# A change to a kernel

A Trainium2 kernel in raw Bass. Each change is traced through the code before it is run; then its result is given, and at the end why.

## The inputs

From the reference program:

~~~python
kernel_name = 'mk_perceiver_d2_seqx_r2_265d1f'
~~~

The reference program's inputs, by name, type and shape:

~~~text
x: float32 [16, 64, 512]
ctx_1024: float32 [16, 512, 512]
mask_1xSxS2_ff0: float32 [1, 64, 512]
mask_1x1xSxS2_fk1: float32 [1, 1, 64, 512]
L0_xattn_kernel_q: float32 [512, 512]
L0_xattn_bias_q: float32 [512]
L0_xattn_kernel_k: float32 [512, 512]
L0_xattn_bias_k: float32 [512]
L0_xattn_kernel_v: float32 [512, 512]
L0_xattn_bias_v: float32 [512]
L0_attn_conv_w: float32 [512, 4]
L0_attn_Wq: float32 [512, 256]
L0_attn_Wkg: float32 [512, 256]
L0_attn_Wv: float32 [512, 512]
L0_attn_Wg: float32 [512, 512]
L0_attn_bg: float32 [512]
L0_attn_Wout: float32 [512, 512]
L0_attn_aug_balance: float32 [256]
L0_ffn_weight: float32 [512, 512]
L0_ffn_bias: float32 [512]
L1_xattn_Wq: float32 [512, 512]
L1_xattn_bq: float32 [512]
L1_xattn_Wk: float32 [512, 512]
L1_xattn_bk: float32 [512]
L1_xattn_Wv: float32 [512, 512]
L1_xattn_bv: float32 [512]
L1_xattn_Wo: float32 [512, 512]
L1_xattn_bo: float32 [512]
L1_attn_Wq: float32 [512, 512]
L1_attn_bq: float32 [512]
L1_attn_Wk: float32 [512, 512]
L1_attn_bk: float32 [512]
L1_attn_Wv: float32 [512, 512]
L1_attn_bv: float32 [512]
L1_ffn_wi: float32 [2048, 512]
L1_ffn_bi: float32 [2048]
L1_ffn_wo: float32 [512, 2048]
L1_ffn_bo: float32 [512]
L1_ffn_lora_A: float32 [8, 16, 512]
L1_ffn_lora_B: float32 [8, 2048, 16]
L1_ffn_gate_w: float32 [8, 512]
L1_ffn_gate_b: float32 [8]
~~~

## The kernel

This version passes the check below. Parts that the changes do not touch are left out, as marked.

~~~python
from contextlib import ExitStack
import concourse.bass as bass
from concourse import mybir
F32 = mybir.dt.float32
F32R = mybir.dt.float32r
I32 = mybir.dt.int32
ALU = mybir.AluOpType
ACT = mybir.ActivationFunctionType
AX = mybir.AxisListType
P = 128
NI, NP, D = 16, 64, 512
NK = 512
C = D // P
KT = NK // P
ROWS = NI * NP
G = ROWS // P
PG = NP // G
N2 = ROWS // 512
EPS = 1e-5
GH, GDK, GDV = 16, 16, 32
GATE_NORM = 16.0
DECAY_CLAMP = 43.0
XH, XD = 16, 32
XPAIRS = XH // 2
FF, E, R = 2048, 8, 16
FT = FF // P
def after(engine, *ticks):
    for sem, value in ticks:
        engine.wait_ge(sem, value)
class Count:
    def __init__(self, sem, amount=1):
        self.sem, self.amount, self.n = sem, amount, 0
    def mark(self, ins):
        ins.then_inc(self.sem, self.amount)
        self.n += 1
        return (self.sem, self.n * self.amount)
    def now(self):
        return (self.sem, self.n * self.amount)
class Steps:
    def __init__(self, sem, per, first=0):
        self.sem, self.per, self.first = sem, per, first
    def mark(self, ins):
        ins.then_inc(self.sem, 1)
    def at(self, i, j=None):
        return (self.sem, i * self.per + self.first + (self.per if j is None else j))
def build(nc, a, out):
    ctx = ExitStack()
    names = [0]
    def sem(name):
        return ctx.enter_context(nc.semaphore(name))
    def sb(stack, name, shape, dt=F32):
        return stack.enter_context(nc.sbuf_tensor(name, shape, dt))
    pe, dve, act, pool, sp = nc.tensor, nc.vector, nc.scalar, nc.gpsimd, nc.sync
    with ctx:
        bank = ctx.enter_context(nc.psum_tensor("bank", [P, 8, 512], F32))
        X = sb(ctx, "X", [P, G, D])
        XT = sb(ctx, "XT", [P, C, ROWS])
        W = sb(ctx, "W", [P, 7, C, D])
# ... lines 59 to 62 left out
        def open_spare(tag):
            spare["stack"] = ExitStack()
            spare["W"] = sb(spare["stack"], f"W_{tag}", [P, 2, C, D])
        def slot(n):
            return W[:, n, :, :] if n < 7 else spare["W"][:, n - 7, :, :]
        open_spare("early")
        tpe, tdve, tact, tpool = (Count(sem(n)) for n in ("pe_done", "dve_done", "act_done", "pool_done"))
        def load(dst, src, name, engine=None):
            s = Count(sem(f"ld_{name}"), 16)
            return s.mark((engine or sp).dma_start(dst, src))
        def chain(count, engine, ins):
            t = count.mark(ins)
            after(engine, t)
            return t
        def v(ins):
            return chain(tdve, dve, ins)
# ... lines 79 to 82 left out
        def wload(n, name, dram=None, chunks=C, cols=D, lo=0):
            src = a[name] if dram is None else dram
            return load(slot(n)[:, 0:chunks, lo:lo + cols], src.rearrange("(c p) n -> p c n", p=P), f"{name}")
        s_vec = Count(sem("ld_vec"), 16)
        col = {}
        at = 0
# ... lines 89 to 95 left out
        def pcol(name, c):
            return vecT[:, col[name] + c:col[name] + c + 1]
        w_q0 = wload(0, "L0_xattn_kernel_q")
        w_k0 = wload(1, "L0_xattn_kernel_k")
        w_v0 = wload(2, "L0_xattn_kernel_v")
        chain(tpool, pool, pool.memset(ident[:], 0.0))
        id_ok = chain(tpool, pool, pool.affine_select(
            out=ident[:], in_=ident[:], compare_op=ALU.not_equal, fill=1.0, base=0,
            pattern=[[-1, P]], channel_multiplier=1))
# ... lines 105 to 108 left out
        def transpose_weight(src, dst, free_bank, scale=1.0):
            done = None
            for c in range(C):
                b = free_bank + c % 2
                if c >= 2:
                    after(pe, evac[c - 2])
                else:
                    evac = []
                for o in range(C):
# ... lines 118 to 122 left out
        def batch_of(T, i, n=1):
            return T.rearrange("f c (g i p) -> f c g i p", g=G, i=NI)[:, :, :, i, :]
        def layer_norm_T(stack, tag, order, x_ready, xn, quantise=None):
# ... lines 126 to 128 left out
            half = sb(stack, f"{tag}_half", [P, G])
            expo = tpool.mark(pool.memset(half[:], -0.5))
            after(dve, x_ready)
            for g in range(G):
# ... lines 133 to 138 left out
            after(pool, t, expo)
            t = tpool.mark(pool.tensor_tensor(rstd[:], rstd[:], half[:], ALU.pow))
            after(dve, t)
            normed = []
# ... lines 143 to 148 left out
            for g in range(G):
# ... lines 150 to 156 left out
                if order == "tile":
                    dst = XT[:, :, g * P:(g + 1) * P]
                    src = bank[:, b, :].rearrange("f (c r) -> f c r", c=C)
                else:
                    dst = XT[:].rearrange("f c (i p) -> f c i p", i=NI)[:, :, :, g * PG:(g + 1) * PG]
                    src = bank[:, b, :].rearrange("f (c i p) -> f c i p", c=C, i=NI)
                if g % 2:
                    after(act, t)
                    turned.append(tact.mark(act.copy(dst, src)))
                else:
                    after(dve, t)
                    turned.append(tdve.mark(dve.tensor_copy(dst, src)))
# ... lines 169 to 199 left out
        def bias_rows(stack, name, ready):
            row = sb(stack, f"row_{name}", [P, D])
            t = load(row[:], a[name].rearrange("(o n) -> o n", o=1).to_broadcast([P, D]), f"row_{name}")
            after(pool, t, *ready)
            for g in range(G):
                last = tpool.mark(pool.tensor_tensor(X[:, g, :], X[:, g, :], row[:], ALU.add))
            return last
        def l0_cross_attention():
            ph = ExitStack()
            with ph:
                raw = sb(ph, "raw", [P, 2, 2, KT, D])
                ctxT = sb(ph, "ctxT", [P, 2, C, NK])
                qT = sb(ph, "qT", [P, C, ROWS])
                q2T = sb(ph, "q2T", [P, C, ROWS])
# ... lines 214 to 218 left out
                def load_pair(j, u, step):
                    sp.dma_start(raw[:, u, :, :, :].rearrange("p b k f -> p (b k) f"),
                                 a["ctx_1024"].rearrange("(j b) (k p) f -> j p (b k) f", b=2, p=P)[j]
                                 ).then_inc(raw_s[u], 16)
# ... lines 223 to 234 left out
                    def take_q(m, n, psum, t, u):
                        dst = qT[:, m, n * 512:(n + 1) * 512]
                        after(dve, t)
                        return tdve.mark(dve.tensor_scalar(dst, psum, pcol("L0_xattn_bias_q", m), None, ALU.add))
                    q_ok = project_T(W[:, 0, :, :], XT, C, take_q, (w_q0, *xt_ok))
                    def take_q2(m, n, psum, t, u):
                        after(act, t)
                        return tact.mark(act.mul(q2T[:, m, n * 512:(n + 1) * 512], psum, -scale))
# ... lines 243 to 252 left out
                z = sb(ph, "z", [P, 2, NK])
                pT = sb(ph, "pT", [P, 2, KT, P])
                o = sb(ph, "o", [P, 2, D])
                qs = sb(ph, "qs", [P, 2, C, P])
# ... lines 257 to 261 left out
                staged = Steps(sem("a_staged"), 1)
                score = Steps(sem("a_score"), 1)
                masked = Steps(sem("a_masked"), 1)
                lowest = Steps(sem("a_lowest"), 1)
# ... lines 266 to 274 left out
                def turn_context(j, u, step, first=False):
                    after(pe, (raw_s[u], step * 16 + 16))
                    for r in range(8):
                        b, c = r // C, r % C
                        if not (first and r < 4):
                            after(pe, (ring_v if r % 2 == 0 else ring_a).at(j, (r - 4) // 2 + 1))
                        for k in range(KT):
                            ins = pe.transpose(bank[:, r % 4, k * P:(k + 1) * P],
                                               raw[:, u, b, k, c * P:(c + 1) * P], ident[:])
                        ring.mark(ins)
                        if r % 2 == 0:
                            after(dve, ring.at(j, r + 1))
                            ring_v.mark(dve.tensor_copy(ctxT[:, b, c, :], bank[:, r % 4, :]))
                        else:
                            after(act, ring.at(j, r + 1))
                            ring_a.mark(act.copy(ctxT[:, b, c, :], bank[:, r % 4, :]))
                def stage_q(j, u):
                    ring_q = pool.tensor_copy(qs[:, u, :, :], q2T[:, :, bass.ds(j * P, P)])
                    staged.mark(ring_q)
                def pair(j, u, step, more, load_more):
                    after(pe, ring_v.at(j), ring_a.at(j), staged.at(j))
                    for b in range(2):
                        for c in range(C):
                            ins = pe.matmul(bank[b * NP:(b + 1) * NP, 4, :], qs[:, u, c, b * NP:(b + 1) * NP],
                                            ctxT[:, b, c, :], start=(c == 0), stop=(c == C - 1))
                    score.mark(ins)
                    after(dve, score.at(j))
                    masked.mark(dve.scalar_tensor_tensor(out=z[:, u, :], in0=bank[:, 4, :], scalar=cneg[:, bass.ds(j, 1)],
                                                         in1=mask[:], op0=ALU.add, op1=ALU.add))
                    after(dve, masked.at(j))
                    lowest.mark(dve.tensor_reduce(low[:, u:u + 1], z[:, u, :], AX.X, ALU.min))
                    after(act, lowest.at(j))
                    expd.mark(act.activation(z[:, u, :], z[:, u, :], ACT.Exp, bias=low[:, u:u + 1], scale=-1.0,
                                             accum_out=total[:, u:u + 1]))
                    if more:
                        turn_context(j + 1, 1 - u, step + u)
                        after(pool, score.at(j))
                        stage_q(j + 1, 1 - u)
                    after(dve, expd.at(j))
# ... lines 314 to 316 left out
                    after(pe, normed.at(j))
                    for k in range(KT):
                        ins = pe.transpose(bank[:, 5, k * P:(k + 1) * P], z[:, u, k * P:(k + 1) * P], ident[:])
                    ptd.mark(ins)
                    after(act, ptd.at(j))
                    ptc.mark(act.copy(pT[:, u, :, :], bank[:, 5, :].rearrange("p (k r) -> p k r", k=KT)))
                    after(pe, ptc.at(j))
                    for b in range(2):
                        for k in range(KT):
                            ins = pe.matmul(bank[b * NP:(b + 1) * NP, 6, :], pT[:, u, k, b * NP:(b + 1) * NP],
                                            raw[:, u, b, k, :], start=(k == 0), stop=(k == KT - 1))
                    av.mark(ins)
                    if load_more:
# ... lines 330 to 350 left out
        def l0_gated_attention():
            ph = ExitStack()
            with ph:
# ... lines 354 to 359 left out
                V = sb(ph, "V", [P, G, D])
# ... lines 361 to 369 left out
                bg_in = load(bg[:], a["L0_attn_bg"].rearrange("(o n) -> o n", o=1).to_broadcast([P, D]), "bg", act)
                p_ = lambda ins: chain(tpool, pool, ins)
                p_(pool.memset(hmask[:], 1.0))
                p_(pool.memset(half[:], -0.5))
# ... lines 374 to 398 left out
                def take_qk(m, n, psum, t, u):
                    eng, cnt, cp = (dve, tdve, dve.tensor_copy) if u % 2 else (act, tact, act.copy)
                    after(eng, t)
                    return cnt.mark(cp(XT[:, m, n * 512:(n + 1) * 512], psum))
                qk_ok = project_T(W[:, 4, :, :], xb, 4, take_qk, (w_qk, w_kg, xb_ok))
                qk_ok = (qk_ok[-1], qk_ok[-2])
                flat = lambda ap: ap.rearrange("p c n -> p (c n)")
                b1, b2, b3 = (W[:, s, :, :].rearrange("p c n -> p (c n)") for s in range(3))
                def gate_chain():
# ... lines 408 to 411 left out
                    after(act, t)
                    a_ = lambda ins: chain(tact, act, ins)
                    a_(act.activation(b1, b1, ACT.Exp))
                    yield t
                    t = a_(act.activation(b1, b1, ACT.Ln, bias=1.0))
# ... lines 417 to 421 left out
                    after(act, t)
                    t = a_(act.activation(b2, flat(gt), ACT.Exp, scale=1.0 / GATE_NORM))
                    yield t
                    after(dve, t)
# ... lines 426 to 439 left out
                    after(act, t)
                    a_(act.activation(b1, flat(gt), ACT.Exp, scale=1.0 / GATE_NORM))
                    yield t
                    t = a_(act.activation(b3, flat(gt), ACT.Exp, scale=-1.0 / GATE_NORM))
                    yield t
                    after(dve, t)
# ... lines 446 to 456 left out
                for g in range(G):
                    for which in range(2):
# ... lines 459 to 467 left out
                        if which == 0:
                            after(act, t)
                            taken.append(tact.mark(act.copy(V[:, g, :], bank[:, b, :])))
                        else:
                            after(dve, t)
                            taken.append(tdve.mark(dve.tensor_tensor(sg[:, g, :], bank[:, b, :], bg[:], ALU.add)))
# ... lines 474 to 490 left out
                mom = sb(ph, "mom", [P, 2, GH])
                heads = lambda ap: ap.rearrange("p (h d) -> p h d", h=GH)
                over = lambda ap: ap.unsqueeze(2).broadcast_to([P, GH, GDV])
                stage = Steps(sem("b_stage"), 6)
                amm = Steps(sem("b_amm"), 5)
# ... lines 496 to 510 left out
                def stage_group(g):
                    g0 = bass.ds(g, 1)
                    if not (isinstance(g, int) and g == 0):
                        after(pool, amm.at(g - 1))
                    stage.mark(pool.tensor_copy(Ks[:].unsqueeze(2), Kd[:, :, g0, :]))
                    stage.mark(pool.tensor_copy(qks[:].unsqueeze(2), qk[:, :, g0, :]))
                    for q4 in range(4):
                        stage.mark(pool.tensor_tensor(
                            Qm[:, 4 * q4:4 * q4 + 4, :],
                            Qd[:, q4 // 2, g0, :].broadcast_to([P, 4, P]),
                            hmask[:, 4 * (q4 % 2):4 * (q4 % 2) + 4].unsqueeze(2).broadcast_to([P, 4, P]), ALU.mult))
# ... lines 522 to 543 left out
                def attend(g):
# ... lines 545 to 551 left out
                    after(dve, omm.at(g), sig.at(g))
                    def d_(j, ins):
                        chn.mark(ins)
                        after(dve, chn.at(g, j))
                    for own in range(4):
                        cut = lambda ap: ap.rearrange("p (q h d) -> p q h d", q=4, h=4)[:, :, own, :]
                        col0 = own * P + own * GDV
                        d_(1 + own, dve.tensor_tensor(cut(o[:]), bank[:, 0:4, col0:col0 + GDV], cut(wv[:]), ALU.add))
                    d_(5, dve.tensor_reduce(mom[:, 0, :], heads(o[:]), AX.X, ALU.add))
                    d_(6, dve.tensor_scalar(mom[:, 0, :], mom[:, 0, :], 1.0 / GDV, None, ALU.mult))
                    d_(7, dve.tensor_tensor(heads(o[:]), heads(o[:]), over(mom[:, 0, :]), ALU.subtract))
                    after(act, chn.at(g, 7))
                    sqr.mark(act.activation(sq[:], o[:], ACT.Square))
                    after(dve, sqr.at(g))
                    d_(8, dve.tensor_reduce(mom[:, 1, :], heads(sq[:]), AX.X, ALU.add))
                    d_(9, dve.tensor_scalar(mom[:, 1, :], mom[:, 1, :], 1.0 / GDV, EPS, ALU.mult, ALU.add))
                    after(pool, chn.at(g, 9))
                    rst.mark(pool.tensor_tensor(mom[:, 1, :], mom[:, 1, :], half[:], ALU.pow))
                    ynm.mark(dve.tensor_tensor(o[:], o[:], sg[:, bass.ds(g, 1), :].rearrange("p o d -> p (o d)"), ALU.mult))
                    after(dve, ynm.at(g, 1), rst.at(g))
                    ynm.mark(dve.tensor_tensor(heads(o[:]), heads(o[:]), over(mom[:, 1, :]), ALU.mult))
                def project(g):
                    after(pe, ynm.at(g))
                    for c in range(C):
                        ins = pe.transpose(bank[:, 6, c * P:(c + 1) * P], o[:, c * P:(c + 1) * P], ident[:])
                    ytm.mark(ins)
                    after(act, ytm.at(g))
                    ytc.mark(act.copy(yT[:], bank[:, 6, :].rearrange("f (c r) -> f c r", c=C)))
                    after(pe, ytc.at(g))
                    for c in range(C):
                        ins = pe.matmul(bank[:, 7, :], yT[:, c, :], slot(7)[:, c, :], start=(c == 0), stop=(c == C - 1))
                    prj.mark(ins)
                    after(dve, prj.at(g))
                    xg = X[:, bass.ds(g, 1), :].rearrange("p o d -> p (o d)")
                    xad.mark(dve.tensor_tensor(xg, xg, bank[:, 7, :], ALU.add))
                def group(g, more):
                    mix(g)
                    if more:
                        stage_group(g + 1)
                    if not (isinstance(g, int) and g == 0):
                        project(g - 1)
                    attend(g)
                stage_group(0)
                group(0, True)
                with nc.Fori(1, G - 1) as g:
                    group(g, True)
                group(G - 1, False)
                project(G - 1)
                return xad.at(G - 1)
        FP6_MAX, Q_EPS = 7.5, 1e-30
        MAGIC = 1.5 * 2.0 ** 23 / 8
        def quantise(src, scratch, amax, inv, ready):
            n = src.shape[1]
            blocks = src.rearrange("p g (b k) -> p (g b) k", k=32)
            nb = n * (D // 32)
            wide = lambda ap: ap.unsqueeze(2).broadcast_to([P, nb, 32])
            eb = scratch.rearrange("p (b k) -> p b k", k=32)
            flat_s = src.rearrange("p g d -> p (g d)")
            after(dve, *ready)
            v(dve.tensor_reduce(amax, blocks, AX.X, ALU.max, apply_absolute_value=True))
            v(dve.tensor_scalar(amax, amax, 1.0 / FP6_MAX, Q_EPS, ALU.mult, ALU.max))
            v(dve.reciprocal(inv, amax))
            v(dve.tensor_tensor(blocks, blocks, wide(inv), ALU.mult))
            v(dve.tensor_scalar(scratch.bitcast(I32), flat_s.bitcast(I32), 0x7F800000, None, ALU.bitwise_and))
            v(dve.tensor_scalar(scratch, scratch, 1.0, MAGIC, ALU.max, ALU.mult))
            v(dve.scalar_tensor_tensor(out=flat_s, in0=flat_s, scalar=-2.0 ** -21, in1=scratch, op0=ALU.add, op1=ALU.add))
            v(dve.tensor_tensor(flat_s, flat_s, scratch, ALU.subtract))
            return v(dve.tensor_tensor(blocks, blocks, wide(amax), ALU.mult))
        def l0_quantised_linear():
            ph = ExitStack()
            with ph:
                w_raw = wload(8, "L0_ffn_weight")
                xn = sb(ph, "xn3", [P, G, D])
                wdT = sb(ph, "wdT", [P, C, D])
                scratch = sb(ph, "qscratch", [P, 4 * D])
                amax = sb(ph, "amax", [P, 4 * D // 32])
                inv = sb(ph, "inv", [P, 4 * D // 32])
                for s, name in enumerate(("L1_xattn_Wq", "L1_xattn_Wk", "L1_xattn_Wv", "L1_xattn_Wo")):
                    w_x[name] = wload(s, name)
                wq_ok = quantise(slot(8), scratch[:], amax[:], inv[:], (w_raw,))
                after(pe, wq_ok)
                wd_ok, _ = transpose_weight(slot(8), wdT, 4)
                def q_rows(x, normed):
                    first = quantise(x[:, 0:4, :], scratch[:], amax[:], inv[:], (normed[3],))
                    second = quantise(x[:, 4:8, :], scratch[:], amax[:], inv[:], (normed[7],))
                    return [first] * 4 + [second] * 4
                xt_ok = layer_norm_T(ph, "n3", "tile", tdve.now(), xn, q_rows)
                b_ok = bias_rows(ph, "L0_ffn_bias", (xt_ok[2],))
                return add_rows(wdT, XT, (*xt_ok, wd_ok), b_ok)
        w_x = {}
        def l1_cross_attention():
            ph = ExitStack()
            with ph:
                raw = slot(4)
                PR = W[:, 5:7, :, :].rearrange("p s c n -> p (s c) n")
                qT = W[:, 1:3, :, :].rearrange("p s c n -> p (s c n)").rearrange("p (c n) -> p c n", c=C)
                Wkv = sb(ph, "Wkv", [P, 2, 2, C, D], F32R)
                ctxT = sb(ph, "ctxT4", [P, 2, C, NK], F32R)
                KTb = sb(ph, "KTb", [P, 2, C, NK], F32R)
                Vb = sb(ph, "Vb", [P, 2, KT, D], F32R)
                QB = sb(ph, "QB", [P, 2, XPAIRS, P], F32R)
                PT = sb(ph, "PT", [P, 2, 2, KT, 2, P], F32R)
                mask = sb(ph, "mask4", [P, NK])
                low = sb(ph, "low4", [P, XPAIRS])
                total = sb(ph, "total4", [P, XPAIRS])
                carrier = sb(ph, "carrier", [P, 2])
                scale = float(XD) ** -0.5
                raw_s = sem("raw4_in")
                def load_context(i):
                    sp.dma_start(raw[:], a["ctx_1024"].rearrange("i (k p) f -> i p k f", p=P)[i]).then_inc(raw_s, 16)
                load_context(0)
                m_in = [load(mask[h * NP:(h + 1) * NP, :], a["mask_1x1xSxS2_fk1"][0, 0], f"mask4_{h}", act) for h in range(2)]
                after(dve, *m_in)
                mask_ok = v(dve.tensor_scalar(mask[:], mask[:], 1e9, None, ALU.mult))
                qb_zero = tpool.mark(pool.memset(QB[:].bitcast(F32), 0.0))
                for n, name in enumerate(("L1_xattn_Wk", "L1_xattn_Wv")):
                    after(act, w_x[name])
                    t = tact.mark(act.copy(Wkv[:, 0, n, :, :], W[:, 1 + n, :, :]))
                    after(dve, t)
                    w_split = tdve.mark(dve.tensor_tensor(Wkv[:, 1, n, :, :], W[:, 1 + n, :, :],
                                                          Wkv[:, 0, n, :, :].bitcast(F32), ALU.subtract))
                xn = PR.rearrange("p j n -> p (j n)").rearrange("p (g d) -> p g d", g=G)
                xt_ok = layer_norm_T(ph, "n4", "batch", tdve.now(), xn)
                b_ok = bias_rows(ph, "L1_xattn_bo", (xt_ok[2],))
                def take_q(m, n, psum, t, u):
                    after(dve, t, w_split)
                    return tdve.mark(dve.tensor_scalar(qT[:, m, n * 512:(n + 1) * 512], psum,
                                                       pcol("L1_xattn_bq", m), -scale, ALU.add, ALU.mult))
                q_ok = project_T(W[:, 0, :, :], XT, C, take_q, (w_x["L1_xattn_Wq"], *xt_ok))
                oT = XT
                after(pe, w_split, q_ok[-1])
                AHEAD, USES = 12, 20
                ring = sem("c_ring")
                ring_a = sem("c_ring_a")
                ring_v = sem("c_ring_v")
                def use(i, k, fill, high, low_half, view=lambda x: x, bias=None, free=True):
                    b = bank[:, k % 4, :]
                    n = i * USES + (k + 1)
                    if free:
                        after(pe, (ring_v, i * USES + (k - 3)))
                    fill(b).then_inc(ring, 1)
                    after(act, (ring, n))
                    (act.copy(high, view(b)) if bias is None else
                     act.activation(high, b, ACT.Identity, bias=bias)).then_inc(ring_a, 1)
                    after(dve, (ring_a, n))
                    rounded = high.bitcast(F32)
                    (dve.tensor_tensor(low_half, view(b), rounded, ALU.subtract) if bias is None else
                     dve.scalar_tensor_tensor(out=low_half, in0=b, scalar=bias, in1=rounded, op0=ALU.add,
                                              op1=ALU.subtract)).then_inc(ring_v, 1)
                def out_of_ring(i, k):
                    return (ring_v, i * USES + (k + 1))
                def product(dst, stationary, moving, steps):
                    passes = [(s_, x, y) for s_ in range(steps) for x, y in ((0, 0), (0, 1), (1, 0))]
                    for n, (s_, x, y) in enumerate(passes):
                        ins = pe.matmul(dst, stationary(x, s_), moving(y, s_), start=(n == 0), stop=(n == len(passes) - 1))
                    return ins
                def context_T(i, k0, c, first=False):
                    def fill(b):
                        for k in range(KT):
                            ins = pe.transpose(b[:, k * P:(k + 1) * P], raw[:, k, c * P:(c + 1) * P], ident[:])
                        return ins
                    use(i, k0 + c, fill, ctxT[:, 0, c, :], ctxT[:, 1, c, :], free=not first)
                def keys_T(i, k0, m):
                    if m == 0:
                        after(pe, out_of_ring(i, k0 - 1))
                    use(i, k0 + m, lambda b: product(b, lambda h, c: Wkv[:, h, 0, c, m * P:(m + 1) * P],
                                                     lambda h, c: ctxT[:, h, c, :], C),
                        KTb[:, 0, m, :], KTb[:, 1, m, :], bias=pcol("L1_xattn_bk", m))
                def values(i, k0):
                    for k in range(KT):
                        use(i, k0 + k, lambda b, k=k: product(b, lambda h, c: ctxT[:, h, c, k * P:(k + 1) * P],
                                                              lambda h, c: Wkv[:, h, 1, c, :], C),
                            Vb[:, 0, k, :], Vb[:, 1, k, :])
                score = Steps(sem("c_score"), XPAIRS)
                lowest = Steps(sem("c_low"), XPAIRS)
                expd = Steps(sem("c_exp"), XPAIRS)
                recip = Steps(sem("c_recip"), XPAIRS)
                normed = Steps(sem("c_norm"), XPAIRS)
                qblk = Steps(sem("c_qblk"), 8)
                av = Steps(sem("c_av"), 1)
                avc_v = Steps(sem("c_avc_v"), 2)
                avc_a = Steps(sem("c_avc_a"), 2)
                def q_blocks(i):
                    for q4 in range(4):
                        r = slice(32 * q4, 32 * q4 + 32)
                        block = lambda h: QB[r, h, q4 // 2::2, NP * (q4 % 2):NP * (q4 % 2) + NP]
                        q_i = qT[r, :, bass.ds(i * NP, NP)]
                        if q4:
                            after(pool, qblk.at(i, 2 * q4))
                        qblk.mark(pool.tensor_copy(block(0), q_i))
                        after(pool, qblk.at(i, 2 * q4 + 1))
                        qblk.mark(pool.tensor_tensor(block(1), q_i, block(0).bitcast(F32), ALU.subtract))
                def softmax_tail(i, j):
                    after(dve, expd.at(i, j + 1))
                    recip.mark(dve.reciprocal(total[:, j:j + 1], total[:, j:j + 1]))
                    after(dve, recip.at(i, j + 1))
                    normed.mark(dve.tensor_scalar(PR[:, j, :], PR[:, j, :], total[:, j:j + 1], None, ALU.mult))
                def logits(i, j):
                    if j >= 2:
                        after(pe, lowest.at(i, j - 1))
                    score.mark(product(bank[:, 4 + j % 2, :], lambda h, _: QB[:, h, j, :],
                                       lambda h, _: KTb[:, h, j // 2, :], 1))
                    after(dve, score.at(i, j + 1))
                    if j >= 2:
                        softmax_tail(i, j - 2)
                    else:
                        dve.memset(carrier[:, j:j + 1], 0.0)
                    lowest.mark(dve.tensor_tensor_reduce(out=PR[:, j, :], in0=bank[:, 4 + j % 2, :], in1=mask[:], scale=1.0,
                                                         scalar=3.0e38, op0=ALU.add, op1=ALU.min,
                                                         accum_out=low[:, j:j + 1]))
                    after(act, lowest.at(i, j + 1))
                    expd.mark(act.activation(PR[:, j, :], PR[:, j, :], ACT.Exp, bias=low[:, j:j + 1], scale=-1.0,
                                             accum_out=total[:, j:j + 1]))
                def probabilities_T(i, k0, j):
                    after(pe, normed.at(i, j + 1))
                    def fill(b):
                        for k in range(KT):
                            ins = pe.transpose(b[:, k * P:(k + 1) * P], PR[:, j, k * P:(k + 1) * P], ident[:])
                        return ins
                    m = j // 2
                    use(i, k0 + j, fill, PT[:, m % 2, 0, :, j % 2, :], PT[:, m % 2, 1, :, j % 2, :],
                        view=lambda b: b.rearrange("p (k r) -> p k r", k=KT))
                def attend(i, k0, m):
                    after(pe, out_of_ring(i, k0 + 2 * m + 1))
                    return product(bank[:, 6 + m // 2, (m % 2) * 256:(m % 2) * 256 + 256],
                                   lambda h, k: Vb[:, h, k, m * P:(m + 1) * P],
                                   lambda h, k: PT[:, m % 2, h, k, :, :].rearrange("p j r -> p (j r)"), KT)
                def step(i, more, load_more):
                    after(pe, qblk.at(i), out_of_ring(i, 7))
                    k0 = AHEAD
                    if more:
                        after(pe, (raw_s, (i + 2) * 16))
                        context_T(i, k0, 0)
                        context_T(i, k0, 1)
                        logits(i, 0)
                        context_T(i, k0, 2)
                        logits(i, 1)
                        context_T(i, k0, 3)
                        if load_more:
                            after(sp, (ring, i * USES + (k0 + C)))
                            load_context(i + 2)
                        for m in range(C):
                            if m < C - 1:
                                logits(i, 2 * m + 2)
                                logits(i, 2 * m + 3)
                            else:
                                softmax_tail(i, XPAIRS - 2)
                                softmax_tail(i, XPAIRS - 1)
                                after(pool, score.at(i))
                                q_blocks(i + 1)
                            keys_T(i, k0 + C, m)
                        k0 += 8
                    else:
                        for j in range(XPAIRS):
                            logits(i, j)
                        softmax_tail(i, XPAIRS - 2)
                        softmax_tail(i, XPAIRS - 1)
                    for m in range(C + 1):
                        if m < C:
                            probabilities_T(i, k0, 2 * m)
                            probabilities_T(i, k0, 2 * m + 1)
                        if m == 1:
                            after(pe, out_of_ring(i, AHEAD - 1))
                        if m >= 1:
                            ins = attend(i, k0, m - 1)
                    av.mark(ins)
                    for q4 in range(4):
                        r = slice(32 * q4, 32 * q4 + 32)
                        src = bank[r, 6:8, :].rearrange("f b (m n) -> f (b m) n", m=2)[:, :, NP * q4:NP * q4 + NP]
                        src = src.rearrange("f m (g p) -> f m g p", g=G)
                        dst = batch_of(oT[r, :, :], i)
                        if q4 % 2:
                            after(act, av.at(i))
                            avc_a.mark(act.copy(dst, src))
                        else:
                            after(dve, av.at(i))
                            avc_v.mark(dve.tensor_copy(dst, src))
                    if more:
                        values(i, k0 + 8)
                after(pool, qb_zero, b_ok, q_ok[-1])
                q_blocks(0)
                after(pe, (raw_s, 16))
                for c in range(C):
                    context_T(0, 0, c, first=True)
                after(sp, (ring, C))
                load_context(1)
                for m in range(C):
                    keys_T(0, C, m)
                values(0, 8)
                with nc.Fori(0, NI - 2) as i:
                    step(i, True, True)
                step(NI - 2, True, False)
                step(NI - 1, False, False)
                after(dve, avc_v.at(NI - 1), avc_a.at(NI - 1))
                for c in range(C):
                    bv_ok = tdve.mark(dve.tensor_scalar(oT[:, c, :], oT[:, c, :], pcol("L1_xattn_bv", c), None, ALU.add))
                return add_rows(W[:, 3, :, :], oT, (bv_ok, w_x["L1_xattn_Wo"]), b_ok)
        def l1_linear_attention():
            ph = ExitStack()
            with ph:
                w_in = [wload(4 + n, f"L1_attn_W{'qkv'[n]}") for n in range(3)]
                bq = sb(ph, "bq5", [P, D])
                bq_in = load(bq[:], a["L1_attn_bq"].rearrange("(o n) -> o n", o=1).to_broadcast([P, D]), "bq5", act)
                wT = sb(ph, "wT5", [P, 3, C, D])
                kT = sb(ph, "kT5", [P, C, ROWS])
                vT = sb(ph, "vT5", [P, C, ROWS])
                V = sb(ph, "V5", [P, NI // 2, D])
                q = sb(ph, "q5", [P, D])
                qT = sb(ph, "qT5", [P, C, P])
                at = sb(ph, "at5", [P, P])
                block = sb(ph, "block5", [P, P])
                low = sb(ph, "low5", [P, 2])
                ext = sb(ph, "ext5", [P, 2, NI])
                scale = float(D) ** -0.5
                chain(tpool, pool, pool.memset(block[:], 0.0))
                for h in range(2):
                    blk_ok = chain(tpool, pool, pool.memset(block[h * NP:(h + 1) * NP, h * NP:(h + 1) * NP], 1.0))
                after(pe, *w_in)
                wt_ok = None
                for n in range(3):
                    wt_ok, _ = transpose_weight(W[:, 4 + n, :, :], wT[:, n, :, :], 4, scale=-1.0 if n == 0 else 1.0)
                    after(pe, wt_ok)
                load_mixture_out(wt_ok)
                after(dve, bq_in)
                v(dve.tensor_scalar(bq[:], bq[:], -1.0, None, ALU.mult))
                xt_ok = layer_norm_T(ph, "n5", "batch", tdve.now(), V[:])
                after(dve, vec_ok)
                def softmax_positions(T, m, bias_name, factor):
                    def take(_, n, psum, t, u):
                        after(act, t)
                        return tact.mark(act.activation(T[:, m, n * 512:(n + 1) * 512], psum, ACT.Identity,
                                                        bias=pcol(bias_name, m)))
                    return take
                def softmax_over_positions(T, m, ready, factor, slot):
                    seg = T[:, m, :].rearrange("f (i p) -> f i p", i=NI)
                    wide = ext[:, slot, :].unsqueeze(2).broadcast_to([P, NI, NP])
                    after(dve, *ready)
                    v(dve.tensor_reduce(ext[:, slot, :], seg, AX.X, ALU.max))
                    t = v(dve.tensor_tensor(seg, seg, wide, ALU.subtract))
                    after(act, t)
                    t = tact.mark(act.activation(T[:, m, :], T[:, m, :], ACT.Exp))
                    after(dve, t)
                    v(dve.tensor_reduce(ext[:, slot, :], seg, AX.X, ALU.add))
                    v(dve.reciprocal(ext[:, slot, :], ext[:, slot, :]))
                    if factor != 1.0:
                        v(dve.tensor_scalar(ext[:, slot, :], ext[:, slot, :], factor, None, ALU.mult))
                    return v(dve.tensor_tensor(seg, seg, wide, ALU.mult))
                after(pe, *xt_ok, wt_ok)
                taken = []
                soft = []
                u = 0
                for T, n_w, name, factor in ((vT, 2, "L1_attn_bv", 1.0), (kT, 1, "L1_attn_bk", scale)):
                    for m in range(C):
                        halves = []
                        for n in range(N2):
                            b = u % 4
                            if u >= 4:
                                after(pe, taken[u - 4])
                            for c in range(C):
                                ins = pe.matmul(bank[:, b, :], wT[:, n_w, c, m * P:(m + 1) * P],
                                                XT[:, c, n * 512:(n + 1) * 512], start=(c == 0), stop=(c == C - 1))
                            after(act, tpe.mark(ins))
                            taken.append(tact.mark(act.activation(T[:, m, n * 512:(n + 1) * 512], bank[:, b, :],
                                                                  ACT.Identity, bias=pcol(name, m))))
                            halves.append(taken[-1])
                            u += 1
                        soft.append(softmax_over_positions(T, m, halves, factor, m % 2))
                after(pe, soft[C - 1])
                rows = []
                for j in range(NI // 2):
                    b = 4 + j % 2
                    if j >= 2:
                        after(pe, rows[j - 2])
                    for c in range(C):
                        ins = pe.transpose(bank[:, b, c * P:(c + 1) * P], vT[:, c, j * P:(j + 1) * P], ident[:])
                    after(act, tpe.mark(ins))
                    rows.append(tact.mark(act.copy(V[:, j, :], bank[:, b, :])))
                oT = vT
                after(pe, soft[-1], taken[-1], *rows[-2:])
                after(dve, blk_ok)
                prev = None
                for j in range(NI // 2):
                    cols = slice(j * P, (j + 1) * P)
                    if prev is not None:
                        after(pe, prev["q"])
                    for c in range(C):
                        ins = pe.matmul(bank[:, 0, :], XT[:, c, cols], wT[:, 0, c, :], start=(c == 0), stop=(c == C - 1))
                    t = tpe.mark(ins)
                    after(dve, t)
                    if prev is not None:
                        after(dve, prev["qT"])
                    q_free = v(dve.tensor_tensor_reduce(out=q[:], in0=bank[:, 0, :], in1=bq[:], scale=1.0, scalar=3.0e38,
                                                        op0=ALU.add, op1=ALU.min, accum_out=low[:, 0:1]))
                    after(act, q_free)
                    t = tact.mark(act.activation(q[:], q[:], ACT.Exp, bias=low[:, 0:1], scale=-1.0, accum_out=low[:, 1:2]))
                    after(dve, t)
                    v(dve.reciprocal(low[:, 1:2], low[:, 1:2]))
# ... lines 949 to 982 left out
        def load_mixture_out(ready):
            after(sp, ready)
            src = a["L1_ffn_wo"].rearrange("(c p) f -> c p f", p=P)
            for c in range(C):
                w_m.append(load(slot(4 + c).rearrange("p c n -> p (c n)"), src[c], f"ffn_wo_{c}"))
        def l1_mixture():
            ph = ExitStack()
            with ph:
# ... lines 991 to 1007 left out
                BT = sb(ph, "BT", [P, FF])
                AT = sb(ph, "AT", [P, C, P])
# ... lines 1010 to 1014 left out
                S = sb(ph, "S6", [P, G, E])
                T = sb(ph, "T6", [P, G, E])
# ... lines 1017 to 1021 left out
                spread = sb(ph, "spread", [2 * E, 2, P])
                p_ = lambda ins: chain(tpool, pool, ins)
                rank_ok = p_(pool.iota(rank[:], pattern=[[-1, E]], base=E, channel_multiplier=0,
                                       allow_small_or_imprecise_dtypes=True))
# ... lines 1026 to 1052 left out
                z_ok = tpe.mark(ins)
                wide = lambda ap: ap.unsqueeze(2).broadcast_to([P, G, E])
                ranks = rank[:].unsqueeze(1).broadcast_to([P, G, E])
                after(dve, t, ld[3], rank_ok)
# ... lines 1057 to 1060 left out
                after(act, t)
                t = tact.mark(act.activation(S[:], S[:], ACT.Exp))
                after(dve, t)
                v(dve.tensor_reduce(m1[:], S[:], AX.X, ALU.add))
# ... lines 1065 to 1086 left out
                def turn(parts, dst):
                    nonlocal u
                    b = u % 4
                    if u >= 4:
                        after(pe, evac[u - 4])
                    for k, part in enumerate(parts):
                        ins = pe.transpose(bank[:, b, k * P:(k + 1) * P], part, ident[:])
                    after(act, tpe.mark(ins))
                    evac.append(tact.mark(act.copy(dst, bank[:, b, :])))
                    u += 1
# ... lines 1097 to 1122 left out
                def hidden(n, f, u):
                    b = u % 4
                    cols = slice(n * 512, (n + 1) * 512)
                    if u >= 4:
                        after(pe, relu2[u - 4])
                    for c in range(C):
                        pe.matmul(bank[:, b, :], wiT[:, c, f * P:(f + 1) * P], XT[:, c, cols], start=(c == 0), stop=False)
                    t = tpe.mark(pe.matmul(bank[:, b, :], BT[:, f * P:(f + 1) * P], z1[:, cols], start=False, stop=True))
                    after(act, t)
                    if u >= 2:
                        after(act, joined[u - 2])
                    relu1.append(tact.mark(act.activation(h1[:, u % 2, :], bank[:, b, :], ACT.Relu, bias=pcol("L1_ffn_bi", f))))
                def second(n, f, u):
                    b = u % 4
                    cols = slice(n * 512, (n + 1) * 512)
                    after(pe, relu1[u])
                    t = tpe.mark(pe.matmul(bank[:, b, :], BT[:, f * P:(f + 1) * P], z2[:, cols], start=False, stop=True,
                                           skip_group_check=True))
                    after(dve, t)
                    if u >= 2:
                        after(dve, produced[u - 2])
                    relu2.append(v(dve.tensor_scalar(h2[:, u % 2, :], bank[:, b, :], pcol("L1_ffn_bi", f), 0.0, ALU.add, ALU.max)))
                    joined.append(tdve.mark(dve.tensor_tensor(h2[:, u % 2, :], h2[:, u % 2, :], h1[:, u % 2, :], ALU.add)))
# ... lines 1146 to 1170 left out
        def store(x_ok):
            after(sp, x_ok, *w_m)
            s_out = Count(sem("st_out"), 16)
            for i in range(NI):
                t = s_out.mark(sp.dma_start(out[i].rearrange("(g p) f -> p g f", p=PG), X[i * PG:(i + 1) * PG, :, :]))
            after(sp, t)
# ... lines 1177 to 1187 left out
LAST = 6
_INS = ['x', 'ctx_1024', 'mask_1xSxS2_ff0', 'mask_1x1xSxS2_fk1',
# ... lines 1190 to 1196 left out
def kernel(**inputs):
# ... lines 1198 to 1203 left out
    for name in _INS:
        arr = _np.ascontiguousarray(inputs[name])
        arrays[f"in_{name}_dram"] = arr
        aps[name] = nc.dram_tensor(f"in_{name}_dram", arr.shape, _mybir.dt.from_np(arr.dtype),
                                   kind="ExternalInput").ap()
    out = nc.dram_tensor("out_0_dram", (NI, NP, D), F32, kind="ExternalOutput").ap()
# ... lines 1210 to 1213 left out
~~~

## The check

Each version is built for the chip and then run in the instruction-level simulator with its race detector on. The run must end, and the outputs must be finite and agree with the reference within bounds. A version can fail by a data race, a semaphore race, a deadlock, NaN or inf, wrong values, a read of memory that it has not written, or a refusal by the build. The simulator fills memory that was never written with NaN and refuses most reads of bytes that still belong to an earlier tile.

## Change 1, to the kernel above

~~~diff
--- before.py
+++ after.py
@@ -654,12 +654,14 @@
                 mask = sb(ph, "mask4", [P, NK])
                 low = sb(ph, "low4", [P, XPAIRS])
                 total = sb(ph, "total4", [P, XPAIRS])
-                carrier = sb(ph, "carrier", [P, 2])
+                carrier = sb(ph, "carrier", [P, 3])
                 scale = float(XD) ** -0.5
                 raw_s = sem("raw4_in")
                 def load_context(i):
                     sp.dma_start(raw[:], a["ctx_1024"].rearrange("i (k p) f -> i p k f", p=P)[i]).then_inc(raw_s, 16)
                 load_context(0)
+                zero_ok = tpool.mark(pool.memset(carrier[:], 0.0))
+                after(act, zero_ok)
                 m_in = [load(mask[h * NP:(h + 1) * NP, :], a["mask_1x1xSxS2_fk1"][0, 0], f"mask4_{h}", act) for h in range(2)]
                 after(dve, *m_in)
                 mask_ok = v(dve.tensor_scalar(mask[:], mask[:], 1e9, None, ALU.mult))
@@ -717,11 +719,10 @@
                     use(i, k0 + m, lambda b: product(b, lambda h, c: Wkv[:, h, 0, c, m * P:(m + 1) * P],
                                                      lambda h, c: ctxT[:, h, c, :], C),
                         KTb[:, 0, m, :], KTb[:, 1, m, :], bias=pcol("L1_xattn_bk", m))
-                def values(i, k0):
-                    for k in range(KT):
-                        use(i, k0 + k, lambda b, k=k: product(b, lambda h, c: ctxT[:, h, c, k * P:(k + 1) * P],
-                                                              lambda h, c: Wkv[:, h, 1, c, :], C),
-                            Vb[:, 0, k, :], Vb[:, 1, k, :])
+                def value_rows(i, k0, k):
+                    use(i, k0 + k, lambda b: product(b, lambda h, c: ctxT[:, h, c, k * P:(k + 1) * P],
+                                                     lambda h, c: Wkv[:, h, 1, c, :], C),
+                        Vb[:, 0, k, :], Vb[:, 1, k, :])
                 score = Steps(sem("c_score"), XPAIRS)
                 lowest = Steps(sem("c_low"), XPAIRS)
                 expd = Steps(sem("c_exp"), XPAIRS)
@@ -777,35 +778,36 @@
                                    lambda h, k: Vb[:, h, k, m * P:(m + 1) * P],
                                    lambda h, k: PT[:, m % 2, h, k, :, :].rearrange("p j r -> p (j r)"), KT)
                 def step(i, more, load_more):
-                    after(pe, qblk.at(i), out_of_ring(i, 7))
+                    act.activation(carrier[:, 2:3], carrier[:, 2:3], ACT.Exp)
+                    for k in range(KT):
+                        value_rows(i, KT + C, k)
+                        if k == 0:
+                            after(pe, qblk.at(i), out_of_ring(i, 7))
+                        logits(i, k)
                     k0 = AHEAD
                     if more:
                         after(pe, (raw_s, (i + 2) * 16))
-                        context_T(i, k0, 0)
-                        context_T(i, k0, 1)
-                        logits(i, 0)
-                        context_T(i, k0, 2)
-                        logits(i, 1)
-                        context_T(i, k0, 3)
+                        for c in range(C):
+                            context_T(i, k0, c)
                         if load_more:
                             after(sp, (ring, i * USES + (k0 + C)))
                             load_context(i + 2)
-                        for m in range(C):
-                            if m < C - 1:
-                                logits(i, 2 * m + 2)
-                                logits(i, 2 * m + 3)
-                            else:
-                                softmax_tail(i, XPAIRS - 2)
-                                softmax_tail(i, XPAIRS - 1)
-                                after(pool, score.at(i))
-                                q_blocks(i + 1)
-                            keys_T(i, k0 + C, m)
+                    logits(i, 4)
+                    logits(i, 5)
+                    if more:
+                        keys_T(i, k0 + C, 0)
+                    logits(i, 6)
+                    logits(i, 7)
+                    if more:
+                        after(pool, score.at(i))
+                        q_blocks(i + 1)
+                        keys_T(i, k0 + C, 1)
+                    softmax_tail(i, XPAIRS - 2)
+                    softmax_tail(i, XPAIRS - 1)
+                    if more:
+                        keys_T(i, k0 + C, 2)
+                        keys_T(i, k0 + C, 3)
                         k0 += 8
-                    else:
-                        for j in range(XPAIRS):
-                            logits(i, j)
-                        softmax_tail(i, XPAIRS - 2)
-                        softmax_tail(i, XPAIRS - 1)
                     for m in range(C + 1):
                         if m < C:
                             probabilities_T(i, k0, 2 * m)
@@ -826,8 +828,6 @@
                         else:
                             after(dve, av.at(i))
                             avc_v.mark(dve.tensor_copy(dst, src))
-                    if more:
-                        values(i, k0 + 8)
                 after(pool, qb_zero, b_ok, q_ok[-1])
                 q_blocks(0)
                 after(pe, (raw_s, 16))
@@ -837,7 +837,6 @@
                 load_context(1)
                 for m in range(C):
                     keys_T(0, C, m)
-                values(0, 8)
                 with nc.Fori(0, NI - 2) as i:
                     step(i, True, True)
                 step(NI - 2, True, False)
~~~

### Trace

1. Diff in order.
 - `carrier` grows from [P, 2] to [P, 3], 4 bytes more per partition.
 - A Pool memset of all of `carrier` is added, marked on `tpool`; ACT waits for it.
 - `values` becomes `value_rows(i, k0, k)`, one ring use per call.
 - `step` begins with an unmarked in-place Exp on `carrier[:, 2:3]`. Four value rows at ring indices 8..11 follow, interleaved with logits 0..3, then contexts, logits 4..7, keys, softmax tails and `q_blocks`.
 - `values(i, k0 + 8)` at the end of `step` and `values(0, 8)` in the prologue are removed.

2. Memset of `carrier`: `zero_ok = tpool.mark(pool.memset(carrier[:], 0.0))`, then `after(act, zero_ok)`. Column 2 is thus 0.0 before ACT reads it. DVE also writes columns 0 and 1 by `dve.memset(carrier[:, j:j+1], 0.0)`. Is that ordered after Pool? ACT waits for `zero_ok`, then issues the `Wkv` copy marked on `tact`, and DVE waits for that copy. Ordered. `Count` gives `qb_zero` the next `tpool` value, so no target is duplicated. Memset on Pool into SBUF is legal.

3. Ring numbers, with USES = 20.
 - The prologue makes uses 0..7, so `ring` = 8.
 - Step 0: values k = 8..11 give n = 9..12; contexts 12..15 give 13..16; keys 16..19 give 17..20; `k0 += 8` puts probabilities at 20..27, n = 21..28.
 - Step 1: values n = 29..32. Contiguous.
 - Step 7: values n = 149..152, probabilities end at 168, and step 8 starts at 169.
 - Step 15: values 309..312, then probabilities at k0 = 12, n = 313..320. Contiguous.
 The bank is `k % 4` with 20 divisible by 4, so rotation holds. The free wait for k = 8 is `ring_v` >= i*20 + 5, four uses back.

4. Does a value row read a finished `ctxT`? For i = 0, `ring_v` >= 5 covers context uses 1..4, both halves. For i = 1, the target 25 covers n = 13..16. The next context overwrites `ctxT` only after ACT waits for its own ring number, and those transposes follow the value matmuls on PE. The Trainium skill says matmuls start and complete in program order, so the reads are over.

5. `Vb`: written by ACT and DVE in the value uses, read in `attend`. Before the first attend stands `after(pe, out_of_ring(i, AHEAD - 1))`, which is `ring_v` >= i*20 + 12, exactly the fourth value row of this step. Overwriting in step i + 1 waits for a ring increment that follows the last attend of step i on PE. Closed in both directions.

6. Logits: PE waits `qblk.at(i)` = 8(i+1) and `out_of_ring(i, 7)` = i*20 + 8 after the first value row and before logit 0. In step 0 that is keys use 7; in step 1 it is 28, the last probability. Both are reachable before the later uses. Banks 4 and 5: logit 2 waits for `lowest` >= 8i + 1, logit 3 for 8i + 2, logit 7 for 8i + 6. Each covers the previous reader of its bank. Logits 0 and 1 of step i + 1 follow a `ring_v` wait whose DVE producer came after the old `lowest` 6 and 7 in the strict FIFO queue.

7. `KTb`: `keys_T` 0 stands after logits 0 and 1, and `keys_T` 1 after logits 2 and 3. Keys 2 and 3 come after logit 7. Each writes `KTb[:, :, m]` only after the readers of that block on PE. `q_blocks(i + 1)` waits for `score.at(i)` = 8(i+1), all eight scores. `QB` is safe.

8. Could the new interleaving deadlock? In step 0, PE issues value 8 and then waits for `qblk` >= 8, met by `q_blocks(0)`. ACT takes value 8, and DVE its low half. Score 1 releases DVE's `lowest`, which releases ACT's Exp. Value 9 needs `ring_v` >= 6, already past. For logit 2, DVE runs `softmax_tail(i, 0)`, needing `expd` 1, issued on ACT earlier. Tails 6 and 7 precede every `probabilities_T`. The raw wait is (i+2)*16: 32 at step 0, from loads 0 and 1; at step 13, 240, from load 14 issued in step 12; at step 14, 256, from load 15 issued in step 13. No cycle.

9. Banks 6 and 7: could attend of step i + 1 overwrite them before the four output copies of step i? Those copies now precede value rows of step i + 1 on both ACT and DVE, and PE passes `out_of_ring(i + 1, 11)` only after both queues did those rows. Closed by that wait.

10. The added line `act.activation(carrier[:, 2:3], carrier[:, 2:3], ACT.Exp)`. Neighbours on ACT: before it, the last ring or output copy; after it, the value copy, which waits for `ring`. Is the next trip's read ordered after this trip's write? The value copy on ACT increments `ring_a`, DVE then `ring_v`, PE then `ring`, and ACT waits on that again before the next trip. The dependence is ordered, so every trip reads what the previous trip wrote.

11. What values does that give? Nothing rewrites column 2: Pool clears it once before the loop, and the DVE memsets use j = 0 and 1 only, by `if j >= 2: ... else`. By hand, from 0.0:
 - step 0: exp(0) = 1
 - step 1: exp(1) = 2.718
 - step 2: exp(2.718) = 15.15
 - step 3: exp(15.15) = about 3.8e6
 - step 4: exp(3.8e6), beyond the fp32 limit near 3.4e38 (reached at about x = 88.7), so inf.
 Steps 5 to 15 keep inf. Is there a clamp or a scale? The call has neither; the default scale is one. Is column 2 read by anything that reaches `out`? No printed line reads it, so outputs would stay right, yet an instruction writes inf on the way, which the check names as a failure.

12. Weighing. The ring numbers, `Vb`, `KTb`, `QB`, PSUM banks and waits all close, and no build rule is broken by the printed operands. Left-out parts of `layer_norm_T`, `project_T` and `add_rows` do not touch `carrier` by any printed name. The one finding is certain on every schedule: the in-place Exp iterates on its own result and overflows in the fifth trip of 16. The forecast is that the run stops on a non-finite value written into `carrier[:, 2:3]` at i = 4. The residual doubt is whether an inf in bytes that never reach an output is noticed.

Verdict before the run: it produces NaN or inf (chance of passing: 12 in 100).

### Result

The version produced NaN or inf.

~~~text
NonfiniteError: dt.float32@carrier_set+2:[[3, 128], [1, 1]]_acted has 128 nonfinite elements, 100%
~~~

## Trying a fix

Steps 10 and 11 found it: the message's `carrier_set+2`, row step 3 and 128 elements are `carrier[:, 2:3]` of the [P, 3] tensor, written by the in-place Exp opening `step`. The repair must keep that Exp's input constant, so its result needs its own column.

~~~diff
--- before.py
+++ after.py
@@ -655,5 +655,5 @@
                 low = sb(ph, "low4", [P, XPAIRS])
                 total = sb(ph, "total4", [P, XPAIRS])
-                carrier = sb(ph, "carrier", [P, 3])
+                carrier = sb(ph, "carrier", [P, 4])
                 scale = float(XD) ** -0.5
                 raw_s = sem("raw4_in")
@@ -779,5 +779,5 @@
                                    lambda h, k: PT[:, m % 2, h, k, :, :].rearrange("p j r -> p (j r)"), KT)
                 def step(i, more, load_more):
-                    act.activation(carrier[:, 2:3], carrier[:, 2:3], ACT.Exp)
+                    act.activation(carrier[:, 3:4], carrier[:, 2:3], ACT.Exp)
                     for k in range(KT):
                         value_rows(i, KT + C, k)
~~~

Column 2 stays at the 0.0 that Pool wrote and ACT waited for, so all 16 trips write exp(0) = 1 into column 3. No count or semaphore target moves, and repeated writes of column 3 keep the ordering of step 10. The new cost is 4 bytes per partition, with a small risk in the unprinted space total. The larger doubt is a fault in steps 5 to 15, which the early stop hid; the ring, bank and buffer waits recount clean. Chance of passing: 88 in 100.

The patched version passed the check.

The pass confirms that the run ends with finite, agreeing outputs once column 2 stays constant; the patched version was not run on a chip. The patch cures the fault, keeps the reordering and adds no wait. "so its result needs its own column" is too strong: a zero scale on the in-place call would also bound it. "steps 5 to 15, which the early stop hid" leaves out the rest of step 4.

## Why change 1 failed

The rule comes from the check: a nonfinite value that an activation computes fails the version, whether or not it reaches an output. Before the change no Exp read its own earlier output from `carrier`.

On a chip the inf would probably do no harm (not run): no printed line but the same Exp reads column 2, and the Trainium skill's page "ScalarE: Activation LUTs" lists +Inf giving +Inf for exp.

The trace in hindsight. The forecast was right, for the right cause. Step 11 decided it, and step 10 supplied the ordering that makes each trip read the previous result.

Recounted, these hold: 20 ring uses in each of steps 0 to 14, 149..152 and 168 at step 7, 309..320 at step 15, raw waits 32, 240 and 256, and the lowest targets 8i + 1, 8i + 2 and 8i + 6.

The result settles step 12's doubt: this inf, in bytes that reach no output, does stop the run. The pass of the patched version, which keeps the reordering, agrees with steps 3 to 9 in the simulator.

To carry over. When a dummy activation is added inside a repeated step, check whether it writes its own input, and iterate the function by hand over all trips. Under this checker a nonfinite result of an activation fails even if it reaches no output.
